# A change to a kernel

A Trainium2 kernel in Tile for eight cores. Each change is traced through the code before it is run; then its result is given, and at the end why.

## The inputs

From the reference program:

~~~python
kernel_name = 'mk_decoder_postln_d1_seqx_r4_c8992e'
~~~

The reference program's inputs, by name, type and shape, before any split over the cores:

~~~text
x: bfloat16 [16, 256, 512]
ctx_2048: bfloat16 [16, 256, 512]
L0_attn_ln_gamma: bfloat16 [512]
L0_attn_ln_beta: bfloat16 [512]
L0_attn_W_in: bfloat16 [1536, 512]
L0_attn_b_in: bfloat16 [1536]
L0_attn_short_w: bfloat16 [1536, 3]
L0_attn_short_b: bfloat16 [1536]
L0_attn_k: bfloat16 [512, 1024]
L0_attn_conv_bias: bfloat16 [512]
L0_attn_W_out: bfloat16 [512, 512]
L0_attn_b_out: bfloat16 [512]
L0_xattn_ssm_kernel: bfloat16 [32, 512]
L0_xattn_D: bfloat16 [32]
L0_ffn_w1: bfloat16 [2048, 512]
L0_ffn_w2: bfloat16 [512, 2048]
~~~

## The kernel

This version passes the check below.

~~~python
import numpy as np
import ml_dtypes
import concourse.bass as bass
import concourse.tile as tile
from concourse import mybir
BF = mybir.dt.bfloat16
F16 = mybir.dt.float16
F32 = mybir.dt.float32
ALU = mybir.AluOpType
ACT = mybir.ActivationFunctionType
AX = mybir.AxisListType
GROUP = [list(range(8))]
EPS = 1e-5
MAGIC = 1536.0
def input_shard_spec():
    e8 = ("core_a", "core_b", "hbm")
    return {
        "x": (None, e8, None),
        "ctx_2048": (None, e8, None),
        "L0_xattn_ssm_kernel": (e8, None),
        "L0_xattn_D": (e8,),
        "L0_ffn_w1": (e8, None),
        "L0_attn_W_in": (e8, None),
        "L0_attn_W_out": (e8, None),
        "L0_ffn_w2": (None, e8),
    }
def _dft_tables():
    t = np.arange(16)[:, None]
    f = np.arange(16)[None, :]
    c, s = np.cos(2 * np.pi * f * t / 32), np.sin(2 * np.pi * f * t / 32)
    re, im = c, -s
    f1, f2, f3 = re + im, re.copy(), im.copy()
    f1[:, 0] = 1.0
    f2[:, 0] = (-1.0) ** t[:, 0]
    f3[:, 0] = 0.0
    fwd = np.zeros((128, 3, 128))
    inv = np.zeros((128, 3, 128))
    g1 = ((c - s) / 16).T
    g2 = (-s / 16).T
    g3 = (-c / 16).T
    g1[0], g2[0], g3[0] = 1 / 32, (-1.0) ** t[:, 0] / 32, 0.0
    for q in range(8):
        sl = slice(q * 16, q * 16 + 16)
        for m, (a, g) in enumerate(zip((f1, f2, f3), (g1, g2, g3))):
            fwd[sl, m, sl] = a
            inv[sl, m, sl] = g
    tau = np.arange(32)[:, None]
    kr, ki = np.cos(2 * np.pi * f * tau / 32), -np.sin(2 * np.pi * f * tau / 32)
    k1, k2, k3 = kr.copy(), ki - kr, kr + ki
    k1[:, 0] = 1.0
    k2[:, 0] = (-1.0) ** tau[:, 0]
    k3[:, 0] = 0.0
    ker = np.zeros((33, 3, 128))
    for m, a in enumerate((k1, k2, k3)):
        ker[:32, m, :] = np.tile(a, (1, 8))
        ker[32, m, :] = np.tile(a[0], 8)
    return fwd, inv, ker
def kernel(tc, ins, outs):
    nc = tc.nc
    x_d, ctx_d = ins["x"], ins["ctx_2048"]
    out = outs[0]
    V, S, G, T = nc.vector, nc.scalar, nc.gpsimd, nc.tensor
    NB = 4
    fwd, inv, ker = _dft_tables()
    tab = np.zeros((128, 6, 128), np.float32)
    tab[:, 0:3] = fwd
    tab[:, 3:6] = inv
    c_tab = nc.inline_tensor(tab.astype(ml_dtypes.bfloat16), name="dft_tab")
    c_ker = nc.inline_tensor(ker.astype(ml_dtypes.bfloat16), name="dft_ker")
    c_id = nc.inline_tensor(np.concatenate([np.eye(128), np.eye(128)[::-1]], 1).astype(ml_dtypes.bfloat16), name="eye_tab")
    c_zero = nc.inline_tensor(np.zeros((4, 128), ml_dtypes.bfloat16), name="zero_tab")
    scratch = nc.dram_tensor("toep_scratch", [4, 640], BF)
    ET = mybir.EngineType
    with tc.sbuf_pool(name="sb", bufs=1) as sb, tc.psum_pool(name="ps", bufs=1) as pp, tc.manual_schedule(engines={ET.PE, ET.SP, ET.DVE, ET.Activation, ET.Pool}):
        def mm(shape, dt=F32):
            return pp.tile(shape, dt, name="mm", tag="mm", bufs=6)
        def tp(shape, dt=BF):
            return pp.tile(shape, dt, name="tp", tag="tp", bufs=2)
        def small(name, n=1):
            return sb.tile([128, n], F32, name=name)
        idf = sb.tile([128, 2, 128], BF, name="idf")
        ident, flip = idf[:, 0, :], idf[:, 1, :]
        mhalf = small("mhalf")
        G.memset(mhalf[:], -0.5)
        mmagic = small("mmagic")
        G.memset(mmagic[:], -MAGIC)
        nc.sync.dma_start(out=scratch[:, 128:640], in_=ins["L0_xattn_ssm_kernel"][:, :])
        nc.scalar.dma_start(out=scratch[:, 0:128], in_=c_zero[:])
        nc.sync.dma_start(out=idf[:], in_=c_id[:])
        wis = sb.tile([96, 2, 512], BF, name="wis", tag="wis")
        nc.sync.dma_start(out=wis[:], in_=ins["L0_attn_W_in"].rearrange("(a p) d -> p a d", p=96))
        warm = small("warm")
        S.copy(out=warm[:], in_=mhalf[:])
        rev = sb.tile([128, 4, 512], BF, name="rev")
        cv4 = ctx_d.rearrange("t (h s) d -> h s t d", s=8)
        xv4 = x_d.rearrange("t (h s) d -> h s t d", s=8)
        ctxs, xts = [], []
        for lst, src, nm in ((ctxs, cv4, "ctxs"), (xts, xv4, "xt")):
            for g in range(2):
                lst.append(sb.tile([128, 2, 512], BF, name=f"{nm}{g}", tag=f"{nm}{g}"))
        for h in range(2):
            nc.sync.dma_start(out=ctxs[0][:, h], in_=cv4[h])
        nc.sync.dma_start(out=rev[:], in_=bass.AP(scratch[:, :].tensor, 1, [[1, 128], [640, 4], [1, 512]]))
        for h in range(4):
            nc.sync.dma_start(out=xts[h // 2][:, h % 2], in_=xv4[h])
        dbc = sb.tile([128, 4], BF, name="dbc")
        G.dma_start(out=dbc[:], in_=ins["L0_xattn_D"][:].unsqueeze(0).to_broadcast([128, 4]))
        par_a = sb.tile([32, 128], BF, name="par_a")
        G.dma_start(out=par_a[0:4, :], in_=ins["L0_attn_ln_gamma"][:].rearrange("(a p) -> a p", p=128))
        G.dma_start(out=par_a[4:8, :], in_=ins["L0_attn_ln_beta"][:].rearrange("(a p) -> a p", p=128))
        G.dma_start(out=par_a[8:20, :], in_=ins["L0_attn_b_in"][:].rearrange("(a p) -> a p", p=128))
        G.dma_start(out=par_a[20:32, :], in_=ins["L0_attn_short_b"][:].rearrange("(a p) -> a p", p=128))
        par_w = sb.tile([12, 128, 3], BF, name="par_w")
        G.dma_start(out=par_w[:], in_=ins["L0_attn_short_w"][:, :].rearrange("(a p) w -> a p w", p=128))
        for h in range(2):
            nc.sync.dma_start(out=ctxs[1][:, h], in_=cv4[2 + h])
        wos = sb.tile([64, 512], BF, name="wos", tag="sp", bufs=2)
        nc.sync.dma_start(out=wos[:], in_=ins["L0_attn_W_out"][:, :])
        kload = sb.tile([128, 4, 32], BF, name="kload")
        kT = sb.tile([33, 512], BF, name="kT")
        kertab = sb.tile([33, 3, 128], BF, name="kertab")
        dD = sb.tile([128, 4, 128], BF, name="dD", tag="ob", bufs=2)
        w1s = sb.tile([128, 1024], BF, name="w1s", tag="y2a")
        nc.sync.dma_start(out=w1s[:].rearrange("p (a d) -> p a d", a=2), in_=ins["L0_ffn_w1"].rearrange("(a p) d -> p a d", p=128))
        w2s = sb.tile([128, 1024], BF, name="w2s", tag="y2b")
        nc.sync.dma_start(out=w2s[:].rearrange("p (a f) -> p a f", a=4), in_=ins["L0_ffn_w2"].rearrange("(a p) f -> p a f", p=128))
        tabs = sb.tile([128, 6, 128], BF, name="tabs")
        nc.sync.dma_start(out=tabs[:], in_=c_tab[:])
        ones = sb.tile([128, 128], F32, name="ones")
        G.memset(ones[:], 1.0)
        id16 = sb.tile([128, 128], F16, name="id16")
        G.tensor_copy(out=id16[:], in_=ident)
        for h in range(NB):
            G.tensor_scalar(out=dD[:, h, :], in0=ident, scalar1=dbc[:, h : h + 1], scalar2=1.0, op0=ALU.mult, op1=ALU.mult)
        def win(t, off, dims):
            a = t[:]
            return bass.AP(a.tensor, a.offset + off, [list(a.ap[0])] + dims)
        def ln_stats(src, name):
            st = sb.tile([128, 6], F32, name=name + "s")
            mv = small(name + "m", 2)
            V.bn_stats(out=st[:], in_=src)
            V.bn_aggr(out=mv[:], in_=st[:])
            r, e, nb = small(name + "r"), small(name + "e"), small(name + "n")
            G.tensor_scalar(out=e[:], in0=mv[:, 1:2], scalar1=EPS, scalar2=None, op0=ALU.add)
            G.tensor_tensor(out=r[:], in0=e[:], in1=mhalf[:], op=ALU.pow)
            return mv, r, nb
        def neg_mean(mv, r, nb):
            G.tensor_scalar(out=nb[:], in0=mv[:, 0:1], scalar1=r[:], scalar2=-1.0, op0=ALU.mult, op1=ALU.mult)
        xn = sb.tile([128, 4, 512], BF, name="xn", tag="xn")
        ln1 = {}
        def LN1a(h):
            ln1[h] = ln_stats(xts[h // 2][:, h % 2, :], f"l1{h}")
        def LN1b(h):
            mv, r, _ = ln1[h]
            V.tensor_scalar(
                out=xn[:, h, :], in0=xts[h // 2][:, h % 2, :], scalar1=mv[:, 0:1], scalar2=r[:], op0=ALU.subtract, op1=ALU.mult
            )
        par = sb.tile([128, 68], F32, name="par")
        gam, bet, b_in, s_b, s_w = par[:, 0:4], par[:, 4:8], par[:, 8:20], par[:, 20:32], par[:, 32:68]
        diag = sb.tile([128, 3, 8, 128], BF, name="diag")
        xnT = sb.tile([128, 4, 512], BF, name="xnT")
        E = [5, 9, 4, 8, 0, 6, 10, 1, 7, 11, 2, 3]
        wT_in = sb.tile([128, 8, 4, 192], BF, name="wT_in", tag="wT_in")
        wT_out = sb.tile([128, 8, 4, 64], BF, name="wT_out")
        mw_in = sb.tile([128, 4, 192], BF, name="mw_in")
        mw_out = sb.tile([128, 4, 64], BF, name="mw_out")
        w_mid = {e: sb.tile([128, 4, 128], BF, name=f"w_mid{e}") for e in (4, 10, 7, 1)}
        upbs = [sb.tile([128, 32, 18], BF, name=f"upb{i}") for i in range(4)]
        for u in upbs:
            G.memset(u[:, :, 0:2], 0.0)
        upb = {}
        x1c = {}
        x0 = sb.tile([128, 4, 512], BF, name="x0")
        vv = sb.tile([128, 4, 512], BF, name="vv", tag="vv")
        def params():
            p = tp([128, 72])
            T.transpose(p[:, 0:32], par_a[:], ident[0:32, 0:32])
            for w in range(3):
                T.transpose(p[:, 32 + 12 * w : 44 + 12 * w], par_w[:, :, w], ident[0:12, 0:12])
            V.tensor_copy(out=par[:], in_=p[:, 0:68])
            for e in E:
                if e < 4:
                    continue
                eng = V if e in (5, 9) else G
                for w in range(3):
                    i = w * 12 + e
                    eng.tensor_scalar(
                        out=diag[:, w, e - 4, :], in0=ident, scalar1=s_w[:, i : i + 1], scalar2=1.0, op0=ALU.mult, op1=ALU.mult
                    )
        def xnt(d):
            p = tp([128, 512])
            for h in range(NB):
                T.transpose(p[:, h * 128 : h * 128 + 128], xn[:, h, d * 128 : d * 128 + 128], ident)
            if d == 3:
                S.activation(
                    out=xnT[:, d, :], in_=p[:], func=ACT.Identity, scale=gam[:, d : d + 1], bias=bet[:, d : d + 1]
                )
            else:
                V.tensor_scalar(
                    out=xnT[:, d, :], in0=p[:], scalar1=gam[:, d : d + 1], scalar2=bet[:, d : d + 1], op0=ALU.mult, op1=ALU.add
                )
        def late_loads():
            G.dma_start(out=kload[:], in_=ins["L0_attn_k"].rearrange("(a p) l -> p a l", p=128)[:, :, 0:32])
            G.dma_start(out=kT[32:33, :], in_=ins["L0_attn_conv_bias"][:].unsqueeze(0))
            G.dma_start(out=kertab[:], in_=c_ker[:])
        def gather(dst, src):
            with tc.collective(replica_groups=GROUP, shared_outs=[dst], sems=1) as cc:
                (recv,) = cc.sems
                inc = cc.remote_dma_broadcast_einops(dst, src, remote_sem=recv, repeat="R p f -> S p R f")
                cc.wait_inc(recv, inc, acquire=[dst])
        def wsh_in():
            p = tp([128, 4, 192])
            for d in range(4):
                for a in range(2):
                    T.transpose(p[:, d, a * 96 : a * 96 + 96], wis[:, a, d * 128 : d * 128 + 128], ident[0:96, 0:96])
            V.tensor_copy(out=mw_in[:], in_=p[:])
            gather(wT_in[:].rearrange("p r d f -> p r (d f)"), mw_in[:].rearrange("p d f -> p (d f)"))
        def wmid(e):
            r = e * 128 // 192
            V.tensor_copy(out=w_mid[e][:, :, 0:64], in_=wT_in[:, r, :, 128:192])
            V.tensor_copy(out=w_mid[e][:, :, 64:128], in_=wT_in[:, r + 1, :, 0:64])
        def w_chunk(e, d):
            if e in w_mid:
                return w_mid[e][:, d, :]
            r, i = divmod(e * 128, 192)
            return wT_in[:, r, d, i : i + 128]
        def wsh_out():
            p = tp([128, 4, 64])
            for d in range(4):
                T.transpose(p[:, d, :], wos[:, d * 128 : d * 128 + 128], ident[0:64, 0:64])
            S.copy(out=mw_out[:], in_=p[:])
            gather(wT_out[:].rearrange("p r d f -> p r (d f)"), mw_out[:].rearrange("p d f -> p (d f)"))
        def M(e):
            u = mm([128, 512])
            for d in range(4):
                T.matmul(u[:], lhsT=w_chunk(e, d), rhs=xnT[:, d, :], start=(d == 0), stop=(d == 3))
            upb[e] = upbs[E.index(e) % 4]
            S.activation(
                out=upb[e][:, :, 2:18], in_=u[:].rearrange("p (s t) -> p s t", t=16), func=ACT.Identity, bias=b_in[:, e : e + 1]
            )
        def X0(e):
            u = upb[e]
            t = sb.tile([128, 32, 16], F32, name="x0t", tag=("wis", "gt")[e % 2])
            sw = [s_w[:, w * 12 + e : w * 12 + e + 1] for w in range(3)]
            X = V
            X.tensor_scalar(out=t[:], in0=u[:, :, 2:18], scalar1=sw[2], scalar2=s_b[:, e : e + 1], op0=ALU.mult, op1=ALU.add)
            X.scalar_tensor_tensor(out=t[:], in0=u[:, :, 1:17], scalar=sw[1], in1=t[:], op0=ALU.mult, op1=ALU.add)
            dst = x0[:, e, :].rearrange("p (s t) -> p s t", t=16)
            X.scalar_tensor_tensor(out=dst, in0=u[:, :, 0:16], scalar=sw[0], in1=t[:], op0=ALU.mult, op1=ALU.add)
        def D(e):
            u = mm([128, 512])
            for w in range(3):
                T.matmul(
                    u[:].rearrange("p (s t) -> p s t", t=16),
                    lhsT=diag[:, w, e - 4, :],
                    rhs=upb[e][:, :, w : w + 16],
                    start=(w == 0),
                    stop=(w == 2),
                )
            c = e % 4
            if e < 8:
                x1c[c] = sb.tile([128, 512], BF, name="x1c", tag="x1c", bufs=2)
                S.activation(out=x1c[c][:], in_=u[:], func=ACT.Identity, bias=s_b[:, e : e + 1])
            else:
                V.scalar_tensor_tensor(
                    out=vv[:, c, :], in0=u[:], scalar=s_b[:, e : e + 1], in1=x1c[c][:], op0=ALU.add, op1=ALU.mult
                )
        ksp = sb.tile([128, 3, 512], BF, name="ksp")
        strips = sb.tile([128, 4, 512], BF, name="strips")
        kv = sb.tile([128, 4, 4, 576], BF, name="kv")
        def kspec():
            p = tp([32, 4, 128])
            for a in range(4):
                T.transpose(p[:, a, :], kload[:, a, :], ident)
            V.tensor_copy(out=kT[0:32, :], in_=p[:].rearrange("p a c -> p (a c)"))
        def kspec2():
            for m in range(3):
                q = mm([128, 512])
                T.matmul(q[:], lhsT=kertab[:, m, :], rhs=kT[:], start=True, stop=True)
                S.copy(out=ksp[:, m, :], in_=q[:])
        def strip(h):
            p = mm([128, 512])
            T.matmul(p[:], lhsT=flip, rhs=rev[:, h, :], start=True, stop=False)
            T.matmul(p[:, 0:128], lhsT=ident, rhs=dD[:, h, :], start=False, stop=True)
            S.copy(out=strips[:, h, :], in_=p[:])
        def ctx_prep(h):
            p = tp([128, 4, 128])
            for l in range(4):
                T.transpose(p[:, l, :], ctxs[h // 2][:, h % 2, l * 128 : l * 128 + 128], ident)
            c = sb.tile([128, 4, 192], BF, name="ctxT", tag="ctxT", bufs=2)
            V.tensor_copy(out=c[:, :, 0:128], in_=p[:])
            V.tensor_copy(out=c[:, :, 128:192], in_=p[:, :, 0:64])
            V.tensor_tensor(
                out=kv[:, h, :, 0:512].rearrange("p n (g f) -> p n g f", g=4),
                in0=win(c, 0, [[192, 4], [0, 4], [1, 128]]),
                in1=win(c, 0, [[192, 4], [16, 4], [1, 128]]),
                op=ALU.mult,
            )
            V.tensor_tensor(out=kv[:, h, :, 512:576], in0=c[:, :, 0:64], in1=c[:, :, 64:128], op=ALU.mult)
        ssq = small("ssq", 2)
        ssq_all = sb.tile([128, 8, 2], F32, name="ssq_all")
        wn = sb.tile([128, 2, 1024], BF, name="wn", tag="wn")
        mine = sb.tile([128, 2, 1024], BF, name="mine", tag="xn")
        wall = [sb.tile([128, 8, 1024], BF, name=f"wall{j}") for j in range(2)]
        nirms = small("nirms", 2)
        def wstat():
            for j, w in enumerate((w1s, w2s)):
                junk = sb.tile([128, 1024], BF, name="junk", tag="gt")
                S.activation(out=junk[:], in_=w[:], func=ACT.Square, accum_out=ssq[:, j : j + 1])
            with tc.collective(replica_groups=GROUP, shared_outs=[ssq_all[:]], sems=1) as cc:
                (recv,) = cc.sems
                inc = cc.remote_dma_broadcast_einops(ssq_all[:], ssq[:], remote_sem=recv, repeat="R p f -> S p R f")
                cc.wait_inc(recv, inc, acquire=[ssq_all[:]])
        def wquant():
            msp = mm([128, 16])
            T.matmul(msp[:], lhsT=ones[:], rhs=ssq_all[:].rearrange("p r f -> p (r f)"), start=True, stop=True)
            ms = small("ms", 2)
            V.tensor_reduce(out=ms[:], in_=msp[:].rearrange("p (r f) -> p f r", f=2), axis=AX.X, op=ALU.add)
            V.tensor_scalar(out=ms[:], in0=ms[:], scalar1=1.0 / (2048 * 512), scalar2=EPS, op0=ALU.mult, op1=ALU.max)
            irms, half, th, nth = small("irms", 2), small("half", 2), small("th", 2), small("nth", 2)
            G.memset(half[:], 0.5)
            G.tensor_tensor(out=irms[:], in0=ms[:], in1=half[:], op=ALU.pow)
            V.tensor_scalar(out=th[:], in0=irms[:], scalar1=0.5, scalar2=None, op0=ALU.mult)
            V.tensor_scalar(out=nth[:], in0=irms[:], scalar1=-0.5, scalar2=None, op0=ALU.mult)
            V.tensor_scalar(out=nirms[:], in0=irms[:], scalar1=-1.0, scalar2=None, op0=ALU.mult)
            for j, w in enumerate((w1s, w2s)):
                gt = sb.tile([128, 1024], BF, name=f"gt{j}", tag="gt")
                V.tensor_scalar(out=gt[:], in0=w[:], scalar1=th[:, j : j + 1], scalar2=None, op0=ALU.is_gt)
                V.scalar_tensor_tensor(out=wn[:, j, :], in0=w[:], scalar=nth[:, j : j + 1], in1=gt[:], op0=ALU.is_lt, op1=ALU.subtract)
        def wgather(j):
            if j == 0:
                m1 = mine[:, 0, :].rearrange("p (b a f) -> p b a f", b=4, a=2)
                for a in range(2):
                    p = tp([128, 4, 128])
                    for b in range(4):
                        T.transpose(p[:, b, :], wn[:, 0, a * 512 + b * 128 : a * 512 + b * 128 + 128], ident)
                    S.copy(out=m1[:, :, a, :], in_=p[:])
            else:
                m2 = mine[:, 1, :].rearrange("p (b a e) -> p b a e", b=2, a=4)
                for b in range(2):
                    p = tp([128, 4, 128])
                    for a in range(4):
                        T.transpose(p[:, a, :], wn[:, 1, a * 256 + b * 128 : a * 256 + b * 128 + 128], ident)
                    S.copy(out=m2[:, b], in_=p[:])
            with tc.collective(replica_groups=GROUP, shared_outs=[wall[j][:]], sems=1) as cc:
                (recv,) = cc.sems
                inc = cc.remote_dma_broadcast_einops(wall[j][:], mine[:, j, :], remote_sem=recv, repeat="R p f -> S p R f")
                cc.wait_inc(recv, inc, acquire=[wall[j][:]])
        vT, pr, yx, cv = {}, {}, {}, {}
        x2b = sb.tile([128, 2, 512], F32, name="x2b", tag="vv")
        x2t = [sb.tile([128, 512], F32, name=f"x2{g}", tag=f"ctxs{g}")[:] for g in range(2)] + [x2b[:, 0], x2b[:, 1]]
        def VT(h):
            p = tp([128, 512])
            for c in range(4):
                T.transpose(p[:, c * 128 : c * 128 + 128], vv[:, c, h * 128 : h * 128 + 128], ident)
            vT[h] = sb.tile([128, 512], BF, name="vT", tag="vT", bufs=2)
            S.copy(out=vT[h][:], in_=p[:])
        def DFT(h):
            pr[h] = sb.tile([128, 3, 512], BF, name="pr", tag="pr", bufs=2)
            for m in range(3):
                q = mm([128, 512])
                T.matmul(q[:], lhsT=tabs[:, m, :], rhs=vT[h][:], start=True, stop=True)
                sp = sb.tile([128, 512], BF, name="sp", tag="sp", bufs=2)
                S.copy(out=sp[:], in_=q[:])
                V.tensor_tensor(out=pr[h][:, m, :], in0=sp[:], in1=ksp[:, m, :], op=ALU.mult)
        def INV(h):
            y = mm([128, 4, 128])
            for c in range(4):
                for m in range(3):
                    T.matmul(
                        y[:, c, :], lhsT=pr[h][:, m, c * 128 : c * 128 + 128], rhs=tabs[:, 3 + m, :], start=(m == 0), stop=(m == 2)
                    )
            yx[h] = sb.tile([128, 4, 128], BF, name="yx", tag="yx", bufs=2)
            V.tensor_tensor(out=yx[h][:], in0=y[:], in1=x0[:, :, h * 128 : h * 128 + 128], op=ALU.mult)
        ln2, ln3, ln4, x1v = {}, {}, {}, {}
        def OUT(h):
            o = mm([128, 512])
            T.matmul(o[:], lhsT=ident, rhs=xts[h // 2][:, h % 2, :], start=True, stop=False)
            for c in range(4):
                T.matmul(o[:].rearrange("p (r f) -> p r f", r=8), lhsT=yx[h][:, c, :], rhs=wT_out[:, :, c, :], start=False, stop=(c == 3))
            mv, r, nb = ln_stats(o[:], f"l2{h}")
            neg_mean(mv, r, nb)
            ln2[h] = o, r, nb
        def OUTb(h):
            o, r, nb = ln2[h]
            S.activation(out=x1b[:, h, :], in_=o[:], func=ACT.Identity, scale=r[:], bias=nb[:])
        q2 = {}
        def K(h, ns=(0, 1, 2, 3)):
            if h not in cv:
                cv[h] = sb.tile([128, 4, 720], BF, name="cv", tag="cv", bufs=4)
            for n in ns:
                p = mm([128, 4, 128])
                for m in range(n + 1):
                    T.matmul(
                        p[:].rearrange("p g f -> p (g f)"),
                        lhsT=strips[:, h, (n - m) * 128 : (n - m) * 128 + 128],
                        rhs=kv[:, h, m, 0:512],
                        start=(m == 0),
                        stop=(m == n),
                    )
                S.copy(out=cv[h][:, n, 16:720].rearrange("p (g f) -> p g f", g=4)[:, :, 48:176], in_=p[:])
            if 3 in ns:
                p = mm([128, 4, 64])
                for n in range(4):
                    for m in range(n + 1):
                        T.matmul(
                            p[:, n, :],
                            lhsT=strips[:, h, (n - m) * 128 : (n - m) * 128 + 128],
                            rhs=kv[:, h, m, 512:576],
                            start=(m == 0),
                            stop=(m == n),
                        )
                S.copy(out=cv[h][:, :, 0:64], in_=p[:])
                w = cv[h][:, :, 192:720].rearrange("p n (g f) -> p n g f", g=3)
                V.tensor_copy(out=w[:, :, :, 0:48], in_=w[:, :, :, 128:176])
        def QT(h):
            p = tp([128, 4, 128])
            for l in range(4):
                T.transpose(p[:, l, :], x1b[:, h, l * 128 : l * 128 + 128], ident)
            q2[h] = sb.tile([128, 4, 256], BF, name="q2", tag="q2", bufs=2)
            S.copy(out=q2[h][:, :, 64:192], in_=p[:])
            S.copy(
                out=win(q2[h], 0, [[256, 4], [192, 2], [1, 64]]), in_=win(p, 64, [[128, 4], [-64, 2], [1, 64]])
            )
        pd = {}
        def PROD(h):
            pd[h] = sb.tile([128, 4, 8, 128], BF, name="pd", tag="pd", bufs=2)
            C, Q, P = cv[h], q2[h], pd[h]
            V.tensor_tensor(
                out=P[:, :, 0:4, :],
                in0=win(C, 64, [[720, 4], [176, 4], [1, 128]]),
                in1=win(Q, 64, [[256, 4], [16, 4], [1, 128]]),
                op=ALU.mult,
            )
            V.tensor_tensor(
                out=P[:, :, 4:7, :],
                in0=win(C, 224, [[720, 4], [160, 3], [1, 128]]),
                in1=win(Q, 48, [[256, 4], [-16, 3], [1, 128]]),
                op=ALU.mult,
            )
            V.tensor_tensor(
                out=P[:, :, 7, :].rearrange("p n (k f) -> p n k f", k=2),
                in0=win(C, 0, [[720, 4], [0, 2], [1, 64]]),
                in1=Q[:, :, 128:256].rearrange("p n (k f) -> p n k f", k=2),
                op=ALU.mult,
            )
        st1, ds1, st2, ds2 = {}, {}, {}, {}
        xq, xqT, gl, hq, hqT = {}, {}, {}, {}, {}
        def dequant(am, nr, name):
            st, sc, ds = small(name + "s"), small(name + "c"), small(name + "d")
            V.tensor_scalar(out=st[:], in0=am, scalar1=EPS, scalar2=1.0 / 127.0, op0=ALU.max, op1=ALU.mult)
            V.reciprocal(out=sc[:], in_=st[:])
            V.tensor_tensor(out=ds[:], in0=st[:], in1=nr, op=ALU.mult)
            return sc, ds
        def RED(h):
            ro = mm([128, 4, 128])
            for n in range(4):
                T.matmul(ro[:, n, :], lhsT=q2[h][:, n, 64:192], rhs=ident, start=True, stop=False)
                for i in range(8):
                    T.matmul(ro[:, n, :], lhsT=pd[h][:, n, i, :], rhs=ident, start=False, stop=(i == 7))
            rf = ro[:].rearrange("p n l -> p (n l)")
            mv, r, nb = ln_stats(rf, f"l3{h}")
            neg_mean(mv, r, nb)
            ln3[h] = rf, r, nb
        def REDb(h):
            rf, r, nb = ln3[h]
            S.activation(out=x2t[h], in_=rf, func=ACT.Identity, scale=r[:], bias=nb[:])
        def REDc(h):
            x2 = x2t[h]
            am = small(f"am{h}")
            V.tensor_reduce(out=am[:], in_=x2, axis=AX.X, op=ALU.max, apply_absolute_value=True)
            sc, ds1[h] = dequant(am[:], nirms[:, 0:1], f"qa{h}")
            xq[h] = sb.tile([128, 512], F16, name="xq", tag="xq", bufs=2)
            V.tensor_scalar(out=xq[h][:], in0=x2, scalar1=sc[:], scalar2=MAGIC, op0=ALU.mult, op1=ALU.add)
        def XT(h):
            p = tp([128, 4, 128], F16)
            for d in range(4):
                T.transpose(p[:, d, :], xq[h][:, d * 128 : d * 128 + 128], id16[:])
            xqT[h] = sb.tile([128, 4, 128], BF, name="xqT", tag="xqT", bufs=2)
            S.activation(out=xqT[h][:], in_=p[:], func=ACT.Identity, bias=mmagic[:])
        am4 = {}
        def F1(h, f):
            if f == 0:
                if h == 0:
                    gl["t"] = sb.tile([128, 2, 2048], BF, name="g", tag="wT_in")
                gl[h] = gl["t"][:, h % 2, :]
                am4[h] = small(f"an{h}", 4)
            w1v = wall[0][:].rearrange("p r (b f) -> p r b f", b=4)
            hp = mm([128, 512])
            for d in range(4):
                T.matmul(
                    hp[:].rearrange("p (r f) -> p r f", r=2),
                    lhsT=xqT[h][:, d, :],
                    rhs=w1v[:, 2 * f : 2 * f + 2, d, :],
                    start=(d == 0),
                    stop=(d == 3),
                )
            S.activation(out=gl[h][:, f * 512 : f * 512 + 512], in_=hp[:], func=ACT.Gelu, scale=ds1[h][:])
            V.tensor_reduce(
                out=am4[h][:, f : f + 1], in_=gl[h][:, f * 512 : f * 512 + 512], axis=AX.X, op=ALU.max, apply_absolute_value=True
            )
        def F1b(h):
            am = small(f"ao{h}")
            V.tensor_reduce(out=am[:], in_=am4[h][:], axis=AX.X, op=ALU.max)
            sc, ds2[h] = dequant(am[:], nirms[:, 1:2], f"qb{h}")
            hq[h] = sb.tile([128, 2048], F16, name="hq", tag=("strips", "rev")[h % 2])
            V.tensor_scalar(out=hq[h][:], in0=gl[h], scalar1=sc[:], scalar2=MAGIC, op0=ALU.mult, op1=ALU.add)
        def H(h, f):
            if f == 0:
                hqT[h] = sb.tile([128, 16, 128], BF, name="hqT", tag=("x0", "xnT")[h % 2])
            p = tp([128, 4, 128], F16)
            for k in range(4):
                T.transpose(p[:, k, :], hq[h][:, (f * 4 + k) * 128 : (f * 4 + k) * 128 + 128], id16[:])
            S.activation(out=hqT[h][:, f * 4 : f * 4 + 4, :], in_=p[:], func=ACT.Identity, bias=mmagic[:])
        o2 = {}
        def F2(h, q):
            if q == 0:
                o2[h] = mm([128, 512])
            w2v = wall[1][:].rearrange("p r (b e) -> p (r b) e", b=2)
            for k in range(q * 4, q * 4 + 4):
                T.matmul(o2[h][:], lhsT=hqT[h][:, k, :], rhs=w2v[:, k, :], start=(k == 0), stop=(k == 15))
        def F2b(h):
            y2 = sb.tile([128, 512], F32, name="y2", tag=("y2a", "y2b")[h % 2])
            V.scalar_tensor_tensor(out=y2[:], in0=o2[h][:], scalar=ds2[h][:], in1=x2t[h], op0=ALU.mult, op1=ALU.add)
            ln4[h] = (y2,) + ln_stats(y2[:], f"l4{h}")
        def F2c(h):
            y2, mv, r, nb = ln4[h]
            ob = sb.tile([128, 512], BF, name="ob", tag="ob", bufs=2)
            V.tensor_scalar(out=ob[:], in0=y2[:], scalar1=mv[:, 0:1], scalar2=r[:], op0=ALU.subtract, op1=ALU.mult)
            nq = 1 if h < 3 else 2
            ov = out.rearrange("t (r g s) (q d) -> g q s t r d", g=4, s=8, q=nq)
            rcv = sb.tile([128, nq, 8, 512 // nq], BF, name=f"rcv{h}", tag=("kv", "diag")[h % 2])
            for q in range(nq):
                gather(rcv[:, q], ob[:, q * 512 // nq : (q + 1) * 512 // nq])
                (nc.sync, nc.scalar)[q].dma_start(out=ov[h][q], in_=rcv[:, q])
        wsh_in()
        late_loads()
        ctx_prep(0)
        ctx_prep(1)
        strip(0)
        LN1a(0)
        LN1a(1)
        strip(1)
        LN1a(2)
        LN1a(3)
        for h in range(NB):
            LN1b(h)
        K(0)
        params()
        K(1)
        for d in range(4):
            xnt(d)
        wsh_out()
        strip(2)
        strip(3)
        side = {
            0: [kspec],
            2: [wstat, kspec2],
            3: [lambda: ctx_prep(2)],
            5: [lambda: wmid(1)],
            6: [lambda: ctx_prep(3), lambda: wmid(7), wquant],
            10: [lambda: wgather(0)],
        }
        prev = None
        wmid(4)
        for i, e in enumerate(E):
            M(e)
            if prev is not None:
                D(prev)
                prev = None
            if e < 4:
                X0(e)
            else:
                prev = e
            for f in side.get(i, ()):
                f()
            if i == 2:
                wmid(10)
        x1b = sb.tile([128, 4, 512], BF, name="x1b", tag="wn")
        VT(0)
        VT(1)
        K(2, (0, 1))
        DFT(0)
        wgather(1)
        K(2, (2, 3))
        INV(0)
        DFT(1)
        VT(2)
        K(3, (0, 1))
        OUT(0)
        INV(1)
        VT(3)
        DFT(2)
        OUTb(0)
        K(3, (2, 3))
        OUT(1)
        QT(0)
        S.activation(out=warm[:], in_=mhalf[:], func=ACT.Gelu)
        DFT(3)
        PROD(0)
        OUTb(1)
        INV(2)
        QT(1)
        RED(0)
        PROD(1)
        OUT(2)
        REDb(0)
        INV(3)
        OUTb(2)
        REDc(0)
        OUT(3)
        XT(0)
        QT(2)
        RED(1)
        OUTb(3)
        PROD(2)
        REDb(1)
        REDc(1)
        F1(0, 0)
        F1(0, 1)
        QT(3)
        F1(0, 2)
        XT(1)
        F1(0, 3)
        F1b(0)
        RED(2)
        PROD(3)
        REDb(2)
        F1(1, 0)
        F1(1, 1)
        H(0, 0)
        F1(1, 2)
        REDc(2)
        H(0, 1)
        F1(1, 3)
        H(0, 2)
        RED(3)
        F1b(1)
        F2(0, 0)
        H(0, 3)
        REDb(3)
        F2(0, 1)
        XT(2)
        REDc(3)
        F2(0, 2)
        F2(0, 3)
        F1(2, 0)
        F2b(0)
        F1(2, 1)
        F2c(0)
        H(1, 0)
        F1(2, 2)
        H(1, 1)
        F1(2, 3)
        H(1, 2)
        XT(3)
        F1b(2)
        F2(1, 0)
        H(1, 3)
        F2(1, 1)
        F2(1, 2)
        F2(1, 3)
        F1(3, 0)
        F2b(1)
        F1(3, 1)
        F2c(1)
        H(2, 0)
        F1(3, 2)
        H(2, 1)
        F1(3, 3)
        H(2, 2)
        F1b(3)
        F2(2, 0)
        H(2, 3)
        F2(2, 1)
        F2(2, 2)
        H(3, 0)
        F2(2, 3)
        H(3, 1)
        F2b(2)
        F2(3, 0)
        H(3, 2)
        F2c(2)
        F2(3, 1)
        H(3, 3)
        F2(3, 2)
        F2(3, 3)
        F2b(3)
        F2c(3)
~~~

## The check

Each version is built for the chip and then run in the instruction-level simulator with its race detector on. The run must end, and the outputs must be finite and agree with the reference within bounds. A version can fail by a data race, a semaphore race, a deadlock, NaN or inf, wrong values, a read of memory that it has not written, or a refusal by the build. The simulator fills memory that was never written with NaN and refuses most reads of bytes that still belong to an earlier tile. Tile gives a tile its slot at its first write; tiles of one tag take their slots in the order in which the code first writes them, while other ready work may be reordered; a deadlock over slots is found when the kernel is built. The race detector takes semaphore waits and drains, with what follows from them, as order. Queue order serves between TensorE's matmuls and transposes, except in the row-tile case below; on another engine it does not order a compute instruction's write after an earlier compute instruction's read, whatever the distance. It also counts as data races, when nothing orders them, two engines on one PSUM bank and 32-partition quadrant, reads included; two matmuls from different row tiles of one tiling mode into one bank and quadrant; and two Pool instructions in which different Q7 cores both read or both write the same 16 partitions, the cores being counted from each operand's start partition. A wait on an engine's compute instruction covers its earlier compute instructions. Most reads of SBUF or PSUM bytes last written under another tensor's name are refused, padding included.

## Change 1, to the kernel above

~~~diff
--- before.py
+++ after.py
@@ -114,11 +114,11 @@
         G.dma_start(out=par_w[:], in_=ins["L0_attn_short_w"][:, :].rearrange("(a p) w -> a p w", p=128))
         for h in range(2):
             nc.sync.dma_start(out=ctxs[1][:, h], in_=cv4[2 + h])
-        wos = sb.tile([64, 512], BF, name="wos", tag="sp", bufs=2)
+        wos = sb.tile([64, 512], BF, name="wos", tag="pr", bufs=3)
         nc.sync.dma_start(out=wos[:], in_=ins["L0_attn_W_out"][:, :])
         kload = sb.tile([128, 4, 32], BF, name="kload")
         kT = sb.tile([33, 512], BF, name="kT")
-        kertab = sb.tile([33, 3, 128], BF, name="kertab")
+        kertab = sb.tile([33, 3, 128], BF, name="kertab", tag="yx", bufs=2)
         dD = sb.tile([128, 4, 128], BF, name="dD", tag="ob", bufs=2)
         w1s = sb.tile([128, 1024], BF, name="w1s", tag="y2a")
         nc.sync.dma_start(out=w1s[:].rearrange("p (a d) -> p a d", a=2), in_=ins["L0_ffn_w1"].rearrange("(a p) d -> p a d", p=128))
@@ -323,10 +323,14 @@
             V.tensor_scalar(out=th[:], in0=irms[:], scalar1=0.5, scalar2=None, op0=ALU.mult)
             V.tensor_scalar(out=nth[:], in0=irms[:], scalar1=-0.5, scalar2=None, op0=ALU.mult)
             V.tensor_scalar(out=nirms[:], in0=irms[:], scalar1=-1.0, scalar2=None, op0=ALU.mult)
-            for j, w in enumerate((w1s, w2s)):
-                gt = sb.tile([128, 1024], BF, name=f"gt{j}", tag="gt")
-                V.tensor_scalar(out=gt[:], in0=w[:], scalar1=th[:, j : j + 1], scalar2=None, op0=ALU.is_gt)
-                V.scalar_tensor_tensor(out=wn[:, j, :], in0=w[:], scalar=nth[:, j : j + 1], in1=gt[:], op0=ALU.is_lt, op1=ALU.subtract)
+            wth.extend((th, nth))
+        wth = []
+        def wtern(j):
+            w = (w1s, w2s)[j]
+            th, nth = wth
+            gt = sb.tile([128, 1024], BF, name=f"gt{j}", tag="gt")
+            V.tensor_scalar(out=gt[:], in0=w[:], scalar1=th[:, j : j + 1], scalar2=None, op0=ALU.is_gt)
+            V.scalar_tensor_tensor(out=wn[:, j, :], in0=w[:], scalar=nth[:, j : j + 1], in1=gt[:], op0=ALU.is_lt, op1=ALU.subtract)
         def wgather(j):
             if j == 0:
                 m1 = mine[:, 0, :].rearrange("p (b a f) -> p b a f", b=4, a=2)
@@ -356,13 +360,14 @@
             vT[h] = sb.tile([128, 512], BF, name="vT", tag="vT", bufs=2)
             S.copy(out=vT[h][:], in_=p[:])
         def DFT(h):
-            pr[h] = sb.tile([128, 3, 512], BF, name="pr", tag="pr", bufs=2)
+            pr[h] = sb.tile([128, 3, 512], BF, name="pr", tag="pr", bufs=3)
             for m in range(3):
                 q = mm([128, 512])
                 T.matmul(q[:], lhsT=tabs[:, m, :], rhs=vT[h][:], start=True, stop=True)
-                sp = sb.tile([128, 512], BF, name="sp", tag="sp", bufs=2)
-                S.copy(out=sp[:], in_=q[:])
-                V.tensor_tensor(out=pr[h][:, m, :], in0=sp[:], in1=ksp[:, m, :], op=ALU.mult)
+                S.copy(out=pr[h][:, m, :], in_=q[:])
+        def DFTb(h):
+            for m in range(3):
+                V.tensor_tensor(out=pr[h][:, m, :], in0=pr[h][:, m, :], in1=ksp[:, m, :], op=ALU.mult)
         def INV(h):
             y = mm([128, 4, 128])
             for c in range(4):
@@ -452,12 +457,17 @@
             V.reciprocal(out=sc[:], in_=st[:])
             V.tensor_tensor(out=ds[:], in0=st[:], in1=nr, op=ALU.mult)
             return sc, ds
-        def RED(h):
-            ro = mm([128, 4, 128])
-            for n in range(4):
+        rmm = {}
+        def RED(h, part):
+            if part == 0:
+                rmm[h] = mm([128, 4, 128])
+            ro = rmm[h]
+            for n in (2 * part, 2 * part + 1):
                 T.matmul(ro[:, n, :], lhsT=q2[h][:, n, 64:192], rhs=ident, start=True, stop=False)
                 for i in range(8):
                     T.matmul(ro[:, n, :], lhsT=pd[h][:, n, i, :], rhs=ident, start=False, stop=(i == 7))
+            if part == 0:
+                return
             rf = ro[:].rearrange("p n l -> p (n l)")
             mv, r, nb = ln_stats(rf, f"l3{h}")
             neg_mean(mv, r, nb)
@@ -558,8 +568,9 @@
             2: [wstat, kspec2],
             3: [lambda: ctx_prep(2)],
             5: [lambda: wmid(1)],
-            6: [lambda: ctx_prep(3), lambda: wmid(7), wquant],
-            10: [lambda: wgather(0)],
+            6: [lambda: wmid(7), wquant, lambda: wtern(0)],
+            9: [lambda: ctx_prep(3)],
+            10: [lambda: S.activation(out=warm[:], in_=mhalf[:], func=ACT.Gelu)],
         }
         prev = None
         wmid(4)
@@ -581,49 +592,58 @@
         VT(1)
         K(2, (0, 1))
         DFT(0)
-        wgather(1)
+        wgather(0)
         K(2, (2, 3))
+        DFTb(0)
+        DFT(1)
         INV(0)
-        DFT(1)
+        wtern(1)
         VT(2)
+        VT(3)
+        DFTb(1)
         K(3, (0, 1))
         OUT(0)
         INV(1)
-        VT(3)
         DFT(2)
+        wgather(1)
         OUTb(0)
-        K(3, (2, 3))
+        K(3, (2,))
+        QT(0)
+        K(3, (3,))
+        DFTb(2)
+        PROD(0)
         OUT(1)
-        QT(0)
-        S.activation(out=warm[:], in_=mhalf[:], func=ACT.Gelu)
         DFT(3)
-        PROD(0)
         OUTb(1)
         INV(2)
+        DFTb(3)
+        RED(0, 0)
+        RED(0, 1)
         QT(1)
-        RED(0)
+        INV(3)
+        REDb(0)
         PROD(1)
+        REDc(0)
         OUT(2)
-        REDb(0)
-        INV(3)
+        OUT(3)
+        RED(1, 0)
+        XT(0)
+        RED(1, 1)
         OUTb(2)
-        REDc(0)
-        OUT(3)
-        XT(0)
+        F1(0, 0)
         QT(2)
-        RED(1)
         OUTb(3)
-        PROD(2)
+        F1(0, 1)
         REDb(1)
         REDc(1)
-        F1(0, 0)
-        F1(0, 1)
+        F1(0, 2)
         QT(3)
-        F1(0, 2)
-        XT(1)
+        PROD(2)
         F1(0, 3)
         F1b(0)
-        RED(2)
+        RED(2, 0)
+        XT(1)
+        RED(2, 1)
         PROD(3)
         REDb(2)
         F1(1, 0)
@@ -634,7 +654,8 @@
         H(0, 1)
         F1(1, 3)
         H(0, 2)
-        RED(3)
+        RED(3, 0)
+        RED(3, 1)
         F1b(1)
         F2(0, 0)
         H(0, 3)
~~~

### Trace

1. The diff, in order.
   - `wos`: tag `sp` (bufs 2) becomes tag `pr` (bufs 3).
   - `kertab`: its own tag becomes `yx`, bufs 2.
   - `wquant`: the ternary loop leaves; `wth.extend((th, nth))` enters; a new `wtern(j)` writes `gt{j}` and `wn[:, j]`.
   - `DFT`: `pr` gets 3 buffers, `sp` goes, and ScalarE copies PSUM straight into `pr[h][:, m, :]`. The new `DFTb` multiplies by `ksp` in place.
   - `RED(h, part)`: one `mm` bank kept in `rmm[h]`, two halves.
   - `side`: `wtern(0)` at 6, `ctx_prep(3)` at 9, the Gelu on `warm` at 10.
   - The tail is reordered: `wgather(0)`, `wtern(1)`, `wgather(1)`, `DFTb`, split `K(3)`, `RED` halves and others.

2. Tag `pr`. First writes in code order: `wos` (DMA), pr0, pr1, pr2, pr3. Three slots: wos=0, pr0=1, pr1=2. Does pr2 wait on something later? It needs `wos` released; its last readers are the transposes in `wsh_out()`, which runs before the loop. pr3 is first written in `DFT(3)` and needs pr0, last read by `INV(0)`, which now stands before `wtern(1)`. Both are earlier in the code, so no cycle. `wos` is 1024 B in a slot of 3072 B; every pr byte is rewritten by the three copies before it is read.

3. Tag `yx`. `kertab` is first written by `late_loads()`, last read by `kspec2` at i=2. yx0 takes the other slot at `INV(0)`, and yx1 takes `kertab`'s. yx2 at `INV(2)` needs yx0, read by `OUT(0)`, earlier. yx3 at `INV(3)` needs yx1, read by `OUT(1)`, earlier. `kertab` is 768 B against 1024, and `yx[h][:]` is written whole. Closed.

4. `wth` is assigned after `def wquant` but before any call, so the closure finds it. `wquant` runs at i=6, followed in the same list by `wtern(0)`; `th, nth` are then two tiles of their own tags. Tag `gt` has one slot: two junks (i=2), gt0 (i=6), x0t for e=1 (i=7), x0t for e=3 (i=11), gt1 (`wtern(1)` in the tail). Each holder's last reader precedes the next first write. `w1s` and `w2s` are read by `wtern` long before `y2` takes `y2a`/`y2b` in `F2b`.

5. Tag `wn`: does `x1b` take the slot while `wn` is still wanted? `x1b` is first written in `OUTb(0)`. `wtern(1)` writes `wn[:, 1]`, and `wgather(1)` transposes it directly before `OUTb(0)`. `wgather(0)` is earlier still and follows `wtern(0)`. The order holds by one line. `mine` takes `xn`'s slot, last read in `xnt(3)`. The order of collectives stays W_in, W_out, ssq, wall0, wall1, and `F1(0, 0)` comes after the two wall gathers.

6. `DFTb`: out and in0 are the same pattern, both bf16 in SBUF, element for element. Could a 2-port mode spoil the overlap? The Trainium skill's VectorE page gives `tensor_tensor` only 1× and 2×_1P, and the overlap is exact, not shifted. The ScalarE-to-VectorE dependency is on a tile, so a wait is made. Values are as before: bf16 rounding of q, then the product. `DFTb(h)` precedes `INV(h)` for h=0,1,2,3.

7. `vT`, 2 slots: `VT(2)` needs `DFT(0)`, `VT(3)` needs `DFT(1)`; both now stand before `VT(2)`. `DFT(2)` and `DFT(3)` follow.

8. PSUM `mm`, 6 slots. Held across calls: o from `OUT` to `OUTb`, ro from `RED(h,0)` to `REDb`, o2. The densest stretch is `OUT(2)`, `OUT(3)`, `RED(1,0)`, then `F1(0,0)` and `F1(0,1)` before `REDb(1)`: o2, o3, ro1 and the moving hp, 4 banks. `tp` tiles are evacuated in the call that fills them. No deadlock.

9. `RED` halves. Part 0 completes the groups n=0,1 (9 matmuls each, start on the first, stop on the last); part 1 starts n=2. By the PSUM page of the Trainium skill a `first_mm` clears bits of the bank, not data, and no group of that bank is open then. `XT(0)` between the halves writes a `tp` bank. Statistics are read only after part 1.

10. `q2`, 2 slots: `QT(2)` needs q2[0], read by `PROD(0)` and `RED(0,*)`, earlier; `QT(3)` needs q2[1], read by `PROD(1)` and `RED(1,1)`, earlier. `PROD(2)` after `QT(3)` still finds q2[2] live. `pd`: `PROD(2)` after `RED(0,1)`, `PROD(3)` after `RED(1,1)`. `xq`: `REDc(2)` after `XT(0)`; `REDc(3)` after `XT(1)`. `K(3, (2,))` skips the tail branch and `K(3, (3,))` runs it before `PROD(3)`. `ctx_prep(3)` at i=9 precedes `K(3, …)`, and `ctxs1` is overwritten only in `REDb(1)`. `x2b` in tag `vv` waits for `VT(3)`, earlier than `REDb(2)`. `hqT` in tag `x0` follows `INV(3)`.

11. Space: +3072 (third pr), −2048 (sp), −768 (kertab) = +256 B per partition. Sum at 32 B padding:
    - Loads and tables, `idf` through `id16` (`pr` 9216, `yx` 2048 included): 36,992.
    - `xn` 4096, `par` 288, `diag` 8192, `xnT` 4096, `wT_in` 12288, `wT_out` 4096, `mw` 2048, `w_mid` 4096, `upb` 4608, `x0` and `vv` 8192, `x1c` 2048: 54,048, running 91,040.
    - `ksp` 3072, `strips` 4096, `kv` 18432, `ctxT` 3072, `wn` 4096, `wall` 32768, `gt` 2048: 67,584, running 158,624.
    - `cv` 23040, `q2` 4096, `pd` 16384, `vT`, `xq`, `xqT` 6144: 49,664, running 208,288.
    - Small tiles: 2560 + 288 + 1152 = 4000, total 212,288.

    Against 208 KiB = 212,992 this leaves 704 B. With `kertab` untagged the total would be 213,056, over. It fits narrowly; builder constants are not printed.

12. Gelu on `warm` at i=10 reads `mhalf`, both [128, 1] F32; `warm` is rewritten on the same engine and has no consumer. Pool work changes only in order and all its compute operands start at partition 0.

13. Nothing found fails. The riskiest new access is `x1b` written in `OUTb(0)` over `wn`, closed by `wgather(1)` on the line before; next comes the narrow space total. The forecast is a pass.

Verdict before the run: it passes the check (chance of passing: 88 in 100).

### Result

The version passed the check.

## Why change 1 passed

A near version deadlocked:

~~~text
concourse.bass_interp.DeadlockException: Deadlock detected!
Tile x1b_615 (needed by I-785, InstActivation from kernel.py::391) is waiting for a slot of tag 'wn' of pool 'sb' (bufs=1); all of that tag's slots are held by wn_184.
If the tiles on a line above must be live at the same time, raise bufs= for their tag or give some of them another tag.
Core 0, ins I-790, InstTensorCopy from kernel.py::406 deadlocked waiting for instruction I-785, InstActivation from kernel.py::391 to start in instruction I-790
Core 0, ins I-792, InstMatmult from kernel.py::424 deadlocked waiting for instruction I-785, InstActivation from kernel.py::391 to complete in instruction I-792
[cut]
~~~

From that version to this one:

~~~diff
--- before.py
+++ after.py
@@ -606,8 +606,8 @@
         INV(1)
         DFT(2)
+        wgather(1)
         OUTb(0)
         K(3, (2,))
         QT(0)
-        wgather(1)
         K(3, (3,))
         DFTb(2)
~~~

The tightest spot is tag `wn`: one slot, held by `wn` and then by `x1b`, whose first write is the `S.activation` in `OUTb(0)`. The last readers of `wn` are the transposes of `wn[:, 1, ...]` in `wgather(1)`. The code puts `wgather(1)` directly before `OUTb(0)`, so these transposes need nothing from `x1b`; the slot comes free and the activation starts.

The near version calls `wgather(1)` only after `OUTb(0)`, `K(3, (2,))` and `QT(0)`. Its build message names the pair: "Tile x1b_615" waits for a slot of tag 'wn', "held by wn_184". The transposes of `QT(0)` read `x1b`, and on TensorE they come ahead of those that would release `wn`. That TensorE is kept in code order is read from `manual_schedule(engines={ET.PE, ...})`. The message shows this link: I-792, at line 424, stands 33 lines below the activation at line 391, which by count is the `T.transpose` of `QT`, and it waits for I-785 to complete. I-790, at line 406, is by the same count the `S.copy` in the loop of `K`; it stands behind I-785 on ScalarE and waits for it to start.

The rule comes from the check's text and the message: a tile takes its slot at its first write, and with `bufs=1` the earlier holder must be released first. The printed diff between the two versions moves only this call. The build finds the cycle, so no program reaches a chip.

The trace in hindsight. Step 5 decided it: it names `wn` and `x1b` and closes on `wgather(1)` standing directly before `OUTb(0)`; the near version's message confirms that this line matters. One count is false. Step 8, "o2, o3, ro1 and the moving hp, 4 banks": in code order `OUTb(2)` reads o2 before `F1(0, 0)`, so at most three are held there, o2, o3, ro1 and then o3, ro1, hp. Six slots leave the finding standing. The space total of step 11 recounts to 212,288 B, 704 B short of 212,992 B; the pass settles that it fits, builder constants included. Steps 2, 3, 4, 7, 9, 10 and 12 recount as written. No step rests on a guess.

To carry over. When a call is moved in a kernel with one-slot tags, check that the last reader of the old tile stands before the first write of the new one, and before any reader of the new tile on the same engine.
